# A change to a kernel

A Trainium2 kernel in raw Bass. Each change is traced through the code before it is run; then its result is given, and at the end why.

## The inputs

From the reference program:

~~~python
kernel_name = 'mk_adaln_d2_jaxref_r8_e32f8c'
~~~

The reference program's inputs, by name, type and shape:

~~~text
L0_attn_x: float32 [16, 256, 128]
L0_attn_Wq: float32 [128, 128]
L0_attn_bq: float32 [128]
L0_attn_gq: float32 [128]
L0_attn_betaq: float32 [128]
L0_attn_Wk: float32 [128, 128]
L0_attn_bk: float32 [128]
L0_attn_gk: float32 [128]
L0_attn_betak: float32 [128]
L0_attn_Wv: float32 [128, 128]
L0_attn_bv: float32 [128]
L0_attn_gv: float32 [128]
L0_attn_betav: float32 [128]
L0_attn_Wfq: float32 [128, 128]
L0_attn_bfq: float32 [128]
L0_attn_Wfk: float32 [128, 128]
L0_attn_bfk: float32 [128]
L0_attn_ga: float32 [128]
L0_attn_ba: float32 [128]
L0_attn_W1: float32 [128, 512]
L0_attn_b1: float32 [512]
L0_attn_W2: float32 [512, 128]
L0_attn_b2: float32 [128]
L0_ffn_Wqkv: float32 [6, 128, 3072]
L0_ffn_q_scale: float32 [6, 64]
L0_ffn_k_scale: float32 [6, 64]
L0_ffn_Wo: float32 [6, 1024, 128]
L0_ffn_ln_g: float32 [6, 128]
L0_ffn_ln_b: float32 [6, 128]
L0_ffn_W1: float32 [6, 128, 682]
L0_ffn_b1: float32 [6, 682]
L0_ffn_W2: float32 [6, 341, 128]
L0_ffn_b2: float32 [6, 128]
L0_c: float32 [16, 128]
L0_wmod: float32 [128, 768]
L1_attn_Wq: float32 [128, 1024]
L1_attn_Wkv: float32 [128, 128]
L1_attn_Wout: float32 [1024, 128]
L1_attn_bout: float32 [128]
L1_attn_rel_emb: float32 [32, 16]
L1_ffn_w1: float32 [128, 512]
L1_ffn_b1: float32 [512]
L1_ffn_w2: float32 [512, 128]
L1_ffn_b2: float32 [128]
L1_c: float32 [16, 128]
L1_wmod: float32 [128, 768]
~~~

## The kernel

This version passes the check below. Parts that the changes do not touch are left out, as marked.

~~~python
import concourse.bass as bass
from concourse import mybir
from contextlib import ExitStack
F32 = mybir.dt.float32
BF16 = mybir.dt.bfloat16
F32R = mybir.dt.float32r
ALU = mybir.AluOpType
ACT = mybir.ActivationFunctionType
AX = mybir.AxisListType
D = 128
NB = 16
SEQ = 256
TOK = NB * SEQ
GRP = 512
NGRP = TOK // GRP
SPG = GRP // SEQ
TPG = GRP // D
HEADS = 16
HD = 64
INNER = HEADS * HD
# ... lines 21 to 24 left out
GLU = int(D * 4 * 2 / 3)
GCH = 3
GW = -(-GLU // GCH)
WIN = 32
KEYS = 2 * WIN
# ... lines 30 to 34 left out
def three_passes(nc, out, lhs, rhs, start=True, stop=True):
    nc.tensor.matmul(out, lhs[0], rhs[0], start=start, stop=False)
    nc.tensor.matmul(out, lhs[0], rhs[1], start=False, stop=False)
    return nc.tensor.matmul(out, lhs[1], rhs[0], start=False, stop=stop)
# ... lines 39 to 48 left out
def window_attention(nc, layer, g, w):
    yT, ident, identb, maskb = g.yT, g.ident, g.identb, g.maskb
    HG = HEADS // 2
    PR = HG // 2
    UPS = 4
    UPL = UPS * NB
    WPT = 128 // WIN
    VW = HD + 1
    VDMA = [16 * 8, 16 * 8, 16 * 10, 16 * 10]
    with ExitStack() as ctx:
        sb = lambda n, s, d=F32: ctx.enter_context(nc.sbuf_tensor("wa_" + n, s, d))
        ps = lambda n, *s: ctx.enter_context(nc.psum_tensor("wa_" + n, [128, *s, 512], F32))
# ... lines 61 to 68 left out
        xp = [sb(f"x{n}", [128, SEQ], F32R) for n in ("high", "low")]
# ... lines 70 to 78 left out
        qT = sb("qT", [128, 2, PR, 128])
        kT = sb("kT", [128, 2, PR, WIN + SEQ])
        vt = sb("vt", [128, UPS, 2, PR, VW])
        vv = sb("vv", [128, UPS, WPT, PR, VW])
        pb = sb("pb", [128, 2, PR, 2, KEYS])
        pT = sb("pT", [128, 2, PR, 128])
        nm = sb("nm", [128, 2, 2, PR])
        rs = sb("rs", [128, 2, PR])
        on = sb("on", [128, 2, PR, 2, HD])
        oT = sb("oT", [128, 2, HEADS // 2, 128])
        PJ = [ps("pj0"), ps("pj1")]
        TA, TB = ps("ta"), ps("tb")
        SC, OB = ps("sc", 2), ps("ob", 2)
# ... lines 92 to 94 left out
            def was(self, lag):
                return UPS * self.lead + self.k >= lag
            def has(self, lag):
                return self.was(lag) and (not self.tail or self.k < lag)
            def count(self, per, lag, r):
                here = layer * (UPL * per) + (per * (UPS * self.lead + self.k - lag) + r)
                return here if self.loop is None else here + self.loop * (UPS * per)
# ... lines 102 to 113 left out
            def par(self, lag):
                return (self.k - lag) % 2
            def ring(self, lag):
                return (self.k - lag) % UPS
# ... lines 118 to 446 left out
    def __init__(self, at, loop=None, step=1, base=0):
        self.at, self.loop, self.step, self.base = at, loop, step, base
        self.par = at % 2
    def count(self, per, r, lag=0):
        n = self.base + (per * (self.at - lag) + r)
        return n if self.loop is None else n + self.loop * (per * self.step)
    def has(self, lag):
        return self.loop is not None and self.at >= 1 or self.at >= lag
# ... lines 455 to 457 left out
    def cols(self, start=0, size=GRP):
        if self.loop is None:
            return slice(self.at * GRP + start, self.at * GRP + start + size)
        return bass.ds(self.loop * (GRP * self.step) + (self.at * GRP + start), size)
    def seq(self, q):
        if self.loop is None:
            return slice(self.at * SPG + q, self.at * SPG + q + 1)
        return bass.ds(self.loop * (SPG * self.step) + (self.at * SPG + q), 1)
# ... lines 466 to 469 left out
    def turn(t, loop=None):
        for name, lag in order:
# ... lines 472 to 480 left out
def ring_wait(eng, sem, grp, per, lag=2):
# ... lines 482 to 484 left out
def layernorm_modulate(nc, tag, g, dst, scale, bias, from_dram=None):
    with ExitStack() as ctx:
        sb = lambda n, s, d=F32: ctx.enter_context(nc.sbuf_tensor(tag + n, s, d))
        ps = lambda n: ctx.enter_context(nc.psum_tensor(tag + n, [128, GRP], F32))
        sem = phase_semaphores(nc, ctx, tag)
        src = sb("src", [128, 2, TPG, D])
# ... lines 491 to 495 left out
        TA = [ps("ta0"), ps("ta1")]
# ... lines 497 to 504 left out
                def _(sp):
                    tokens = from_dram.rearrange("b (t p) f -> p (b t) f", p=128)
                    def front(u):
                        ring_wait(sp, normed, u, 1)
                        ring_wait(sp, turned, u, 1)
                        t = slice(u.at * TPG, (u.at + 1) * TPG) if u.loop is None else bass.ds(
                            u.loop * (2 * TPG) + u.at * TPG, TPG)
                        sp.dma_start(src[:, u.par], tokens[:, t, :]).then_inc(src_ready[u.par], 16)
                    skewed(sp, LN_ORDER, {"front": front})
# ... lines 514 to 558 left out
            def _(pool):
                def front(u):
                    pool.wait_ge(aggr, u.count(1, 1))
                    nc.gpsimd.tensor_tensor(rstd[:, u.par, :], mv[:, u.par, :, 1], g.eps[:, 0:TPG], ALU.add).then_inc(varp, 1)
                    pool.wait_ge(varp, u.count(1, 1))
                    nc.gpsimd.tensor_tensor(rstd[:, u.par, :], rstd[:, u.par, :], g.mhalf[:, 0:TPG],
                                            ALU.pow).then_inc(rstd_done, 1)
                skewed(pool, LN_ORDER, {"stats": front})
# ... lines 567 to 585 left out
    sb = lambda n, s, d=F32: ctx.enter_context(nc.sbuf_tensor("lw_" + n, s, d))
# ... lines 587 to 596 left out
    xs, loaded = g.lw.xs, g.wa_sems.xs_ready
# ... lines 598 to 600 left out
    fs, loaded = g.lw.fs, g.gm_sems.fs_ready
# ... lines 602 to 611 left out
    lw, loaded = g.lw, g.wa_sems.gated_loaded
# ... lines 613 to 623 left out
def first_attention_weights(nc, g, w):
    with ExitStack() as ctx:
        sem = phase_semaphores(nc, ctx, "fw_")
        loaded, high, pads = sem("loaded"), sem("high"), sem("pads")
        with nc.Block() as block:
            @block.sync
            def _(sp):
                attention_weights_load(sp, 0, g, w, loaded)
                sp.wait_ge(pads, 1)
                shifted_sequence_load(sp, g, 0)
            @block.vector
            def _(dve):
                nc.vector.memset(g.lw.xs[:, 0:1], 0.0)
                nc.vector.memset(g.lw.fs[:, :], 0.0).then_inc(pads, 1)
                full, (hi, lo) = g.lw.wqkv_full, g.lw.wqkv
                dve.wait_ge(loaded, 48)
                nc.vector.tensor_copy(hi[:, :, :], full[:, :, :]).then_inc(high, 1)
                dve.wait_ge(high, 1)
                nc.vector.tensor_tensor(lo[:, :, :], full[:, :, :], hi[:, :, :].bitcast(F32), ALU.subtract)
GM_SEMS = ("w_next", "w_high", "xn_parts", "fs_ready", "fs_turned", "stats", "aggr", "varp", "rstd", "normed", "xn_turned",
           "xn_out", "gate_done", "a_done", "gelu_done", "act_done", "down_done", "y_out")
def gated_mlp(nc, layer, g, w):
    yT, ident = g.yT, g.ident
    with ExitStack() as ctx:
        sb = lambda n, s, d=F32: ctx.enter_context(nc.sbuf_tensor("gm_" + n, s, d))
        ps = lambda n: ctx.enter_context(nc.psum_tensor("gm_" + n, [128, GRP], F32))
# ... lines 650 to 658 left out
        xp = [sb(f"x{n}", [128, GRP], F32R) for n in ("high", "low")]
        gl = sb("gl", [128, 2, GRP])
        hid = sb("hid", [128, 2, GRP])
        TA, TB, Y = ps("ta"), ps("tb"), ps("y")
# ... lines 663 to 682 left out
        with nc.Block() as block:
            @block.sync
            def _(sp):
                attention_weights_load(sp, (layer + 1) % DEPTH, g, w, s.w_next)
                with sp.Fori(0, NGRP - 1) as loop:
                    u = L(1, loop)
                    sp.wait_ge(s.fs_turned, u.n(1, 1, 1))
                    shifted_group_load(sp, g, u)
                sp.wait_ge(s.y_out, L(0).n(1, 1))
                shifted_sequence_load(sp, g, 0)
            @block.tensor
            def _(pe):
# ... lines 695 to 736 left out
            def _(act):
                def norm(u):
# ... lines 739 to 741 left out
                    nc.scalar.activation(xnT[:, :], TB[:, :], ACT.Identity, bias=vec[:, 1:2],
                                         scale=vec[:, 0:1]).then_inc(s.xn_out, 1)
# ... lines 744 to 748 left out
                def multiply(u, turn_later, norm_next, split_next):
                    for j in range(GCH):
# ... lines 751 to 753 left out
                        nc.scalar.activation(gl[0:r, j % 2, :], GT[j % 2][0:r, :], ACT.Gelu,
                                             bias=b1[0:r, 1, j:j + 1]).then_inc(s.gelu_done, 1)
# ... lines 756 to 760 left out
            def _(dve):
                rows = TA[:, :].rearrange("p (t f) -> p t f", t=TPG)
# ... lines 763 to 807 left out
            def _(pool):
                WCOLS = 3 * INNER // (NGRP - 2)
                full, hi, lo = (x[:, :, :].rearrange("p t n -> p (t n)") for x in (g.lw.wqkv_full, *g.lw.wqkv))
                def split_weights(u):
                    here = slice((u.at - 1) * WCOLS, u.at * WCOLS) if u.loop is None else bass.ds(u.loop * WCOLS, WCOLS)
# ... lines 813 to 832 left out
def linear_attention(nc, g, w):
    yT, ident = g.yT, g.ident
    with ExitStack() as ctx:
        sb = lambda n, s, d=F32: ctx.enter_context(nc.sbuf_tensor("la_" + n, s, d))
        ps = lambda n: ctx.enter_context(nc.psum_tensor("la_" + n, [128, GRP], F32))
# ... lines 838 to 863 left out
        nm = sb("nm", [HEADS, SPG])
# ... lines 865 to 885 left out
        with nc.Block() as block:
            @block.sync
            def _(sp):
                for n, v in enumerate((w.Wq, w.Wk, w.Wv)):
                    sp.dma_start(wqkv[:, n, :], v).then_inc(s.loaded, 16)
                for n, v in enumerate((w.Wfq, w.Wfk)):
                    sp.dma_start(wf[:, n, :], v).then_inc(s.loaded, 16)
                for n, v in enumerate((w.bq, w.bk, w.bv, w.gq, w.betaq, w.gk, w.betak, w.bfq, w.bfk, w.ga, w.ba)):
                    sp.dma_start(vec[:, n:n + 1], v.unsqueeze(1)).then_inc(s.loaded, 16)
                for n, v in enumerate((w.gv, w.betav)):
                    sp.dma_start(gvb[:, n, :], v.unsqueeze(0).broadcast_to((128, D))).then_inc(s.loaded, 16)
                for dst, v in ((hmask, w.c_hmask), (hsel, w.c_hsel), (hprobe, w.c_hprobe), (hselT, w.c_hselT)):
                    sp.dma_start(dst[:, :], v).then_inc(s.loaded, 16)
            ALL_LOADED = 16 * 22
            @block.tensor
            def _(pe):
# ... lines 902 to 975 left out
            def _(act):
                act.wait_ge(s.loaded, ALL_LOADED)
                nc.scalar.activation(pk0[:, :], vec[:, 8:9], ACT.Tanh).then_inc(s.pk0_t, 1)
                def project(u):
                    ring_wait(act, s.rowed, u, 3, 1)
                    for n in range(3):
                        act.wait_ge(s.projected, u.count(3, n + 1))
                        nc.scalar.activation(col[:, n, :], A[n][:, :], ACT.Identity,
                                             bias=vec[:, n:n + 1]).then_inc(s.col_out, 1)
                def to_cols(u):
# ... lines 986 to 988 left out
                    for q in range(SPG):
                        nc.scalar.activation(qk[:, u.par, 0, q * SEQ:(q + 1) * SEQ], A[2][:, q * SEQ:(q + 1) * SEQ],
                                             ACT.Identity, bias=vec[:, 4:5], scale=vec[:, 3:4],
                                             accum_out=qsum[:, u.par, q:q + 1]).then_inc(s.qk_out, 1)
                    act.wait_ge(s.coled, u.count(2, 2))
                    nc.scalar.activation(qk[:, u.par, 1, :], A[3][:, :], ACT.Identity, bias=vec[:, 6:7],
                                         scale=vec[:, 5:6]).then_inc(s.qk_out, 1)
                def feature(u):
                    ring_wait(act, s.num_done, u, 2, 1)
                    for n in range(2):
                        act.wait_ge(s.phi_done, u.count(2, n + 1))
                        nc.scalar.activation(phi[:, n, :], B[n][:, :], ACT.Tanh,
                                             bias=vec[:, 7 + n:8 + n]).then_inc(s.tanh_done, 1)
                    act.wait_ge(s.nm_done, u.count(1, 1))
                    ring_wait(act, s.sct_turned, u, 1, 1)
                    for q in range(SPG):
                        nc.scalar.activation(ex[:, q, :], B[2][0:HEADS, q * SEQ:(q + 1) * SEQ], ACT.Exp,
                                             bias=nm[:, q:q + 1], accum_out=tot[:, q:q + 1])
                    nc.scalar.activation(z0[:, :], nm[:, :], ACT.Exp).then_inc(s.exp_done, 1)
                def finish(u):
                    act.wait_ge(s.an_turned, u.count(1, 1))
                    nc.scalar.activation(aT[:, u.cols()], B[1][:, :], ACT.Identity, bias=vec[:, 10:11],
                                         scale=vec[:, 9:10]).then_inc(s.a_out, 1)
                skewed(act, LA_ORDER, {"project": project, "to_cols": to_cols, "feature": feature, "finish": finish})
            @block.vector
            def _(dve):
# ... lines 1015 to 1049 left out
                def weigh(u):
# ... lines 1051 to 1058 left out
                    nc.vector.tensor_tensor(ex[:, :, :], ex[:, :, :], rc[:, :].unsqueeze(2).broadcast_to(
                        (HEADS, SPG, SEQ)), ALU.mult).then_inc(s.ex_done, 1)
# ... lines 1061 to 1071 left out
                def sum_(u):
# ... lines 1073 to 1075 left out
                    nc.vector.scalar_tensor_tensor(out=ks[:, :], in0=sct[:, TPG * HEADS:TPG * HEADS + SPG],
                                                   scalar=pk0[:, 0:1], in1=kv[:, :, D], op0=ALU.mult,
                                                   op1=ALU.add).then_inc(s.ks_done, 1)
# ... lines 1079 to 1084 left out
                def divide(u):
# ... lines 1086 to 1093 left out
                    nc.vector.reciprocal(dn[:, :, :], dn[:, :, :]).then_inc(s.rdn_done, 1)
                    dve.wait_ge(s.rdn_done, u.count(1, 1))
                    for q in range(SPG):
                        nc.vector.tensor_tensor(
# ... lines 1098 to 1100 left out
                            ALU.mult).then_inc(s.ao_done, 1)
# ... lines 1102 to 1110 left out
                def finish(u):
# ... lines 1112 to 1117 left out
                    nc.vector.tensor_tensor(yT[:, u.cols()], yT[:, u.cols()], aT[:, u.cols()], ALU.add).then_inc(s.y_out, 1)
# ... lines 1119 to 1121 left out
            def _(pool):
                pool.wait_ge(s.loaded, ALL_LOADED)
                pool.wait_ge(s.pads, 1)
                def to_rows(u):
                    pool.wait_ge(s.aggr, u.count(1, 1))
                    nc.gpsimd.tensor_tensor(rstd[:, :], mv[:, :, 1], g.eps[:, 0:3 * TPG], ALU.add).then_inc(s.varp, 1)
                    pool.wait_ge(s.varp, u.count(1, 1))
                    nc.gpsimd.tensor_tensor(rstd[:, :], rstd[:, :], g.mhalf[:, 0:3 * TPG], ALU.pow).then_inc(s.rstd_done, 1)
                def to_cols(u):
                    pool.wait_ge(s.normed, u.count(3, 3))
                    ring_wait(pool, s.kv_done, u, 1)
                    nc.gpsimd.tensor_tensor(vt[:, u.par, :, 0:D], row[:, 2, :, :], gvb[:, 0, :].unsqueeze(1).broadcast_to(
                        (128, TPG, D)), ALU.mult).then_inc(s.vt_scaled, 1)
                    pool.wait_ge(s.vt_scaled, u.count(1, 1))
                    nc.gpsimd.tensor_tensor(vt[:, u.par, :, 0:D], vt[:, u.par, :, 0:D], gvb[:, 1, :].unsqueeze(
                        1).broadcast_to((128, TPG, D)), ALU.add).then_inc(s.vt_ready, 1)
                def divide(u):
                    pool.wait_ge(s.aggr2, u.count(1, 1))
                    nc.gpsimd.tensor_tensor(rstd2[:, :], mv2[:, :, 1], g.eps[:, 0:TPG], ALU.add).then_inc(s.varp2, 1)
# ... lines 1141 to 1144 left out
def plain_mlp(nc, tag, g, src, w1_d, b1_d, w2_d, b2_d, gate, skip=None, out_d=None):
    xT, ident = g.xT, g.ident
    with ExitStack() as ctx:
        sb = lambda n, s, d=F32: ctx.enter_context(nc.sbuf_tensor(tag + n, s, d))
        ps = lambda n: ctx.enter_context(nc.psum_tensor(tag + n, [128, GRP], F32))
# ... lines 1150 to 1155 left out
        sm = sb("sm", [128, 2, GRP])
        xo = sb("xo", [128, 2, GRP])
        rows = sb("rows", [128, 2, TPG, D])
# ... lines 1159 to 1161 left out
        loaded, up_done, gelu_done, down_done, sum_done, x_out, turned, row_out = map(sem, (
            "loaded", "up_done", "gelu_done", "down_done", "sum_done", "x_out", "turned", "row_out"))
        stored = [sem("stored0"), sem("stored1")]
        order = [("up", 0), ("down", 1)] + ([("turn", 1)] if out_d is None else [("turn", 2)])
        with nc.Block() as block:
            @block.sync
            def _(sp):
                sp.dma_start(w1[:, :], w1_d).then_inc(loaded, 16)
                for j in range(MCH):
                    sp.dma_start(b1[:, j:j + 1], b1_d[j * 128:(j + 1) * 128].unsqueeze(1)).then_inc(loaded, 16)
                sp.dma_start(w2[:, :, :], w2_d.rearrange("(j p) n -> p j n", p=128)).then_inc(loaded, 16)
                sp.dma_start(b2[:, :], b2_d.unsqueeze(1)).then_inc(loaded, 16)
                if out_d is not None:
                    tokens = out_d.rearrange("b (t p) f -> p (b t) f", p=128)
                    def turn(u):
# ... lines 1177 to 1179 left out
                        sp.dma_start(tokens[:, t, :], rows[:, u.par]).then_inc(stored[u.par], 16)
                    skewed(sp, order, {"turn": turn})
                    for sem_ in stored:
                        sp.wait_ge(sem_, 16 * (NGRP // 2))
            @block.tensor
            def _(pe):
# ... lines 1186 to 1199 left out
                def turn(u):
                    pe.wait_ge(x_out, u.count(1, 1))
# ... lines 1202 to 1207 left out
                if out_d is not None:
# ... lines 1209 to 1211 left out
            def _(act):
                act.wait_ge(loaded, 16 * (3 + MCH))
                def up(u):
                    ring_wait(act, down_done, u, 1)
                    for j in range(MCH):
                        act.wait_ge(up_done, u.count(MCH, j + 1))
                        nc.scalar.activation(hid[:, u.par, j, :], H[j][:, :], ACT.Gelu,
                                             bias=b1[:, j:j + 1]).then_inc(gelu_done, 1)
                skewed(act, order, {"up": up})
            @block.vector
            def _(dve):
                dve.wait_ge(loaded, 16 * (3 + MCH))
                def down(u):
                    dve.wait_ge(down_done, u.count(1, 1))
                    ring_wait(dve, x_out, u, 1)
                    if skip is None:
                        nc.vector.tensor_scalar(sm[:, u.par, :], Y[u.par][:, :], b2[:, 0:1], None,
                                                ALU.add).then_inc(sum_done, 1)
                    else:
                        nc.vector.scalar_tensor_tensor(out=sm[:, u.par, :], in0=Y[u.par][:, :], scalar=b2[:, 0:1],
                                                       in1=skip[:, u.cols()], op0=ALU.add,
                                                       op1=ALU.add).then_inc(sum_done, 1)
                    dve.wait_ge(sum_done, u.count(1, 1))
                    if out_d is not None:
                        ring_wait(dve, turned, u, 1)
                    for q in range(SPG):
                        here = u.cols(q * SEQ, SEQ)
                        to = xT[:, here] if out_d is None else xo[:, u.par, q * SEQ:(q + 1) * SEQ]
                        last = nc.vector.scalar_tensor_tensor(
                            out=to, in0=sm[:, u.par, q * SEQ:(q + 1) * SEQ], scalar=gate[:, u.seq(q)],
                            in1=xT[:, here], op0=ALU.mult, op1=ALU.add)
                    last.then_inc(x_out, 1)
                def turn(u):
                    dve.wait_ge(turned, u.count(1, 1))
                    if u.at >= 2 or u.loop is not None:
                        dve.wait_ge(stored[u.par], Group(u.at - 2, u.loop, 2).turns(16))
                    nc.vector.tensor_copy(rows[:, u.par].rearrange("p t f -> p (t f)"), R[u.par][:, :]).then_inc(row_out, 1)
                steps = {"down": down}
                if out_d is not None:
                    steps["turn"] = turn
                skewed(dve, order, steps)
class PairSlot:
    UPS = HEADS // 2
    def __init__(self, k, loop=None, tail=False):
        self.k, self.loop = k, loop
        self.tail = tail
        self.lead = NB if tail else 1 if loop is not None else 0
    def has(self, lag):
        u = self.k - lag
        return u >= 0 if self.lead == 0 else u < 0 if self.tail else True
    def was(self, lag):
        return self.lead > 0 or self.k >= lag
    def count(self, per, lag, r):
        here = per * (self.UPS * self.lead + self.k - lag) + r
        return here if self.loop is None else here + self.loop * (self.UPS * per)
    def seqs(self, per, lag, r):
        here = per * (self.lead + (self.k - lag) // self.UPS) + r
        return here if self.loop is None else here + self.loop * per
    def cols(self, lag):
        first = (self.lead + (self.k - lag) // self.UPS) * SEQ
        return slice(first, first + SEQ) if self.loop is None else bass.ds(self.loop * SEQ + first, SEQ)
    def seq(self, lag):
        first = self.lead + (self.k - lag) // self.UPS
        return slice(first, first + 1) if self.loop is None else bass.ds(self.loop + first, 1)
    def pair(self, lag):
# ... lines 1277 to 1292 stand in the diff
        hot = sb("hot", [BUCKETS, SPAN])
        ones = sb("ones", [1, HEADS])
        off = sb("off", [1, SPAN])
        swap = sb("swap", [128, 128])
        dist = sb("dist", [HEADS, SPAN])
        hank = sb("hank", [128, HEADS, SEQ])
# ... lines 1299 to 1345 stand in the diff
                nc.tensor.matmul(PY[0:HEADS, 0:SPAN], emb[:, :], hot[:, :], start=True, stop=False)
                nc.tensor.matmul(PY[0:HEADS, 0:SPAN], ones[:, :], off[:, :], start=False, stop=True).then_inc(s.dist_mm, 1)
                pe.wait_ge(s.spread, 16)
                for n in range(HEADS // 2):
                    if n >= 2:
                        pe.wait_ge(s.swap_out, n - 1)
# ... lines 1352 to 1433 stand in the diff
            def _(act):
# ... lines 1435 to 1482 stand in the diff
                    nc.vector.tensor_copy(bias[:, 2 * n:2 * n + 2, 0:128], two[:, :, 128:256])
# ... lines 1484 to 1518 stand in the diff
        sb = lambda n, s, d=F32: ctx.enter_context(nc.sbuf_tensor("md_" + n, s, d))
        sem = phase_semaphores(nc, ctx, "md_")
        c = sb("c", [NB, 2, D])
        e = sb("e", [NB, 2, D])
        cT = sb("cT", [128, 2, NB])
        wm = sb("wm", [128, 2, 6 * D])
        raw = sb("raw", [128, 2, 6, NB])
        sg = sb("sg", [128, 2, 2, NB])
        pc = ctx.enter_context(nc.psum_tensor("md_pc", [128, 512], F32))
        pm = ctx.enter_context(nc.psum_tensor("md_pm", [128, 512], F32))
        names = "loaded exp_done plus inv silu turned cT_out mod_done raw_out sign mag ready consts bf".split()
        s = type("Sems", (), {n: sem(n) for n in names})
        with nc.Block() as block:
            @block.sync
            def _(sp):
                for l in range(2):
                    sp.dma_start(c[:, l, :], w.c[l]).then_inc(s.loaded, 16)
                    sp.dma_start(wm[:, l, :], w.wmod[l]).then_inc(s.loaded, 16)
                sp.dma_start(g.ident[:, :], w.c_ident).then_inc(s.loaded, 16)
                sp.dma_start(g.band[:, :, :], w.c_band.rearrange("t p k -> p t k")).then_inc(s.loaded, 16)
                sp.dma_start(g.cbase[:, :, :, :], w.c_cbase.rearrange("t p j d -> p t j d")).then_inc(s.loaded, 16)
                sp.dma_start(g.sbase[:, :, :, :], w.c_sbase.rearrange("t p j d -> p t j d")).then_inc(s.loaded, 16)
            @block.scalar
            def _(act):
                act.wait_ge(s.loaded, 128)
                nc.scalar.activation(e[:, :, :], c[:, :, :], ACT.Exp, scale=-1.0).then_inc(s.exp_done, 1)
            @block.vector
            def _(dve):
                nc.vector.memset(g.mhalf[:, :], -0.5)
                nc.vector.memset(g.zero, 0.0)
                nc.vector.memset(g.eps[:, :], EPS).then_inc(s.consts, 1)
                dve.wait_ge(s.loaded, 128)
                nc.vector.tensor_copy(g.identb[:, :], g.ident[:, :])
                nc.vector.tensor_copy(g.maskb[:, :, :, :], g.band[:, :, :].unsqueeze(2).broadcast_to(
                    (128, 2, HEADS // 4, KEYS))).then_inc(s.bf, 1)
                dve.wait_ge(s.exp_done, 1)
                nc.vector.tensor_scalar(e[:, :, :], e[:, :, :], 1.0, None, ALU.add).then_inc(s.plus, 1)
                dve.wait_ge(s.plus, 1)
                nc.vector.reciprocal(e[:, :, :], e[:, :, :]).then_inc(s.inv, 1)
                dve.wait_ge(s.inv, 1)
                nc.vector.tensor_tensor(c[:, :, :], c[:, :, :], e[:, :, :], ALU.mult).then_inc(s.silu, 1)
                dve.wait_ge(s.turned, 1)
                nc.vector.tensor_copy(cT[:, :, :], pc[:, 0:2 * NB].rearrange("p (l b) -> p l b", l=2)).then_inc(s.cT_out, 1)
                dve.wait_ge(s.mod_done, 1)
                nc.vector.tensor_copy(raw[:, :, :, :], pm[:, 0:12 * NB].rearrange(
# ... lines 1564 to 1566 left out
                nc.vector.tensor_scalar(g.mod[:, :, 1::3, :], raw[:, :, 1::3, :], 1.0, None, ALU.add)
                nc.vector.tensor_scalar(sg[:, :, :, :], raw[:, :, 2::3, :], 0.0, 2.0, ALU.is_ge, ALU.mult).then_inc(s.sign, 1)
                nc.vector.tensor_scalar(g.mod[:, :, 2::3, :], raw[:, :, 2::3, :], -1.0, None, ALU.mult).then_inc(s.mag, 1)
# ... lines 1570 to 1574 left out
                nc.vector.tensor_scalar(sg[:, :, :, :], sg[:, :, :, :], -1.0, None, ALU.add).then_inc(s.sign, 1)
                dve.wait_ge(s.sign, 2)
                dve.wait_ge(s.mag, 3)
                nc.vector.tensor_tensor(g.mod[:, :, 2::3, :], raw[:, :, 2::3, :], sg[:, :, :, :], ALU.mult).then_inc(s.ready, 1)
            @block.tensor
            def _(pe):
                pe.wait_ge(s.silu, 1)
                for l in range(2):
                    last = nc.tensor.transpose(pc[:, l * NB:(l + 1) * NB], c[:, l, :], g.ident[0:NB, 0:NB])
                last.then_inc(s.turned, 1)
                pe.wait_ge(s.cT_out, 1)
                for l in range(2):
                    for j in range(6):
                        at = (l * 6 + j) * NB
                        last = nc.tensor.matmul(pm[:, at:at + NB], wm[:, l, j * D:(j + 1) * D], cT[:, l, :], start=True, stop=True)
                last.then_inc(s.mod_done, 1)
def build(nc, a, out):
    with ExitStack() as ctx:
        sb = lambda n, s, d=F32: ctx.enter_context(nc.sbuf_tensor(n, s, d))
        g = type("Shared", (), dict(
            xT=sb("xT", [128, TOK]), yT=sb("yT", [128, TOK]),
            ident=sb("ident", [128, 128]), identb=sb("identb", [128, 128], BF16),
            band=sb("band", [128, 2, KEYS]), maskb=sb("maskb", [128, 2, HEADS // 4, KEYS], BF16),
            cbase=sb("cbase", [128, 2, 2, HD]), sbase=sb("sbase", [128, 2, 2, HD]),
            zero=sb("zero", [128, 1])[:, :], mhalf=sb("mhalf", [128, HEADS]), eps=sb("eps", [128, HEADS]), mod=sb("mod", [128, 2, 6, NB])))
# ... lines 1600 to 1627 left out
def gated_residual(nc, g, gate):
    done = nc.alloc_semaphore("gr_done")
    with nc.Block() as block:
        @block.vector
        def _(dve):
            with dve.Fori(0, NB) as b:
                cols = bass.ds(b * SEQ, SEQ)
                nc.vector.scalar_tensor_tensor(out=g.xT[:, cols], in0=g.yT[:, cols], scalar=gate[:, bass.ds(b, 1)],
                                               in1=g.xT[:, cols], op0=ALU.mult, op1=ALU.add).then_inc(done, 1)
            dve.wait_ge(done, NB)
def shape_constants():
# ... lines 1639 to 1643 left out
    first = band & ((r >= WIN) | (k >= WIN))
# ... lines 1645 to 1651 left out
    scale = np.tile(base_scale[None, :] ** power[:, None], (1, 2)).astype(f)
# ... lines 1653 to 1682 left out
~~~

## The check

Each version is built for the chip and then run in the instruction-level simulator with its race detector on. The run must end, and the outputs must be finite and agree with the reference within bounds. A version can fail by a data race, a semaphore race, a deadlock, NaN or inf, wrong values, a read of memory that it has not written, or a refusal by the build. The simulator fills memory that was never written with NaN and refuses most reads of bytes that still belong to an earlier tile. The race detector takes semaphore waits and drains, with what follows from them, as order. Queue order serves between TensorE's matmuls and transposes, except in the row-tile case below; on another engine it does not order a compute instruction's write after an earlier compute instruction's read, whatever the distance. It also counts as data races, when nothing orders them, two engines on one PSUM bank and 32-partition quadrant, reads included; two matmuls from different row tiles of one tiling mode into one bank and quadrant; and two Pool instructions in which different Q7 cores both read or both write the same 16 partitions, the cores being counted from each operand's start partition. A wait on an engine's compute instruction covers its earlier compute instructions. Most reads of SBUF or PSUM bytes last written under another tensor's name are refused, padding included.

## Change 1, to the kernel above

~~~diff
--- before.py
+++ after.py
@@ -1277,16 +1277,21 @@
         return (self.k - lag) % self.UPS
     def par(self, lag):
         return (self.k - lag) % 2
+    def ring(self, lag):
+        return (self.k - lag) % 4
 def multiquery_attention(nc, g, w):
     xT, hT, ident = g.xT, g.yT, g.ident
     SPAN = 384
+    BLOCKS = [slice(0, 128), slice(128, 384)]
     with ExitStack() as ctx:
         sb = lambda n, s, d=F32: ctx.enter_context(nc.sbuf_tensor("mq_" + n, s, d))
         ps = lambda n: ctx.enter_context(nc.psum_tensor("mq_" + n, [128, 512], F32))
         sem = phase_semaphores(nc, ctx, "mq_")
         wq = sb("wq", [128, INNER])
+        wqp = [sb("wq_" + n, [128, INNER], F32R) for n in ("high", "low")]
+        hp = [sb("h_" + n, [128, TOK], F32R) for n in ("high", "low")]
         wkk = sb("wkk", [128, 2, HD])
-        wv = sb("wv", [128, 2, HD])
+        wv = sb("wv", [128, HD])
         wout = sb("wout", [128, HEADS // 2, D])
         bout = sb("bout", [128, 1])
         emb = sb("emb", [BUCKETS, HEADS])
@@ -1299,47 +1304,58 @@
         bias = sb("bias", [128, HEADS, SPAN])
         qT = sb("qT", [128, 2, SEQ])
         kT = sb("kT", [128, SEQ])
-        vT = sb("vT", [128, SEQ])
-        vv = sb("vv", [128, 2, HD + 1])
-        pb = sb("pb", [128, 2, 2, SPAN])
-        nm = sb("nm", [128, 2, 2, 2])
+        vv = sb("vv", [128, 2, HD])
+        pb = sb("pb", [128, 4, 2, SPAN])
+        nm = sb("nm", [128, 4, 2, 2])
+        sm = sb("sm", [128, 4, 2, 2])
+        rs = sb("rs", [128, 2, 2])
         pT = sb("pT", [128, 2, 2, SPAN])
-        rs = sb("rs", [128, 2, 2])
-        on = sb("on", [128, 2, 2, 2, HD])
         oT = sb("oT", [128, 2, SEQ])
         yo = sb("yo", [128, SEQ])
         tick = sb("tick", [128, 2])
         SC = [ps("sc0"), ps("sc1")]
         TR = [ps("tr0"), ps("tr1")]
-        PV, PQ, PO, PY = ps("pv"), ps("pq"), ps("po"), ps("py")
-        names = ("loaded dist_mm dist_out stored spread swapped swap_out pads ones q_done k_out q_out vT_done vT_out v_turned "
-                 "v_out score_done max_done exp_done p_turned p_out pv_done rs_done norm_done o_turned o_out "
+        PQ, PV, PO, PY = ps("pq"), ps("pv"), ps("po"), ps("py")
+        names = ("loaded dist_mm dist_out stored spread swapped swap_out wq_split h_split q_done k_out q_out "
+                 "v_done v_out score_done max_done exp_done rs_done norm_done p_turned p_out pv_done o_out "
                  "y_done yo_done x_out").split()
         s = type("Sems", (), {n: sem(n) for n in names})
-        NLOAD = 12
+        NLOAD = 11
         def run(eng, slot):
             for k in range(8):
                 slot(PairSlot(k))
             with eng.Fori(0, NB - 1) as loop:
                 for k in range(8):
                     slot(PairSlot(k, loop))
-            for k in range(5):
+            for k in range(6):
                 slot(PairSlot(k, tail=True))
         with nc.Block() as block:
             @block.sync
             def _(sp):
                 for dst, src in ((emb[:, :], w.rel_emb), (hot[:, :], w.c_hot), (off[:, :], w.c_off), (swap[:, :], w.c_swap),
                                  (wq[:, :], w.Wq), (wkk[:, 0, :], w.Wkv[:, 0:HD]), (wkk[:, 1, :], w.Wkv[:, 0:HD]),
-                                 (wv[:, 0, :], w.Wkv[:, HD:2 * HD]), (wv[:, 1, :], w.Wkv[:, HD:2 * HD]),
+                                 (wv[:, :], w.Wkv[:, HD:2 * HD]),
                                  (wout[:, :, :], w.Wout.rearrange("(j p) n -> p j n", p=128)),
                                  (bout[:, :], w.bout.unsqueeze(1)), (ones[:, :], w.c_ones)):
                     sp.dma_start(dst, src).then_inc(s.loaded, 16)
                 sp.wait_ge(s.dist_out, 1)
                 sp.dma_start(w.scratch, dist[:, :]).then_inc(s.stored, 16)
                 sp.wait_ge(s.stored, 16)
-                src = w.scratch[:, 0:SEQ].unsqueeze(0)
                 sp.dma_start(hank[:, :, :], bass.AP(tensor=w.scratch.tensor, offset=0,
                                                     ap=[[1, 128], [SPAN, HEADS], [1, SEQ]])).then_inc(s.spread, 16)
+            @block.gpsimd
+            def _(pool):
+                zero = lambda n: g.zero.broadcast_to((128, n))
+                pool.wait_ge(s.loaded, 16 * NLOAD)
+                nc.gpsimd.tensor_tensor(wqp[0][:, :], wq[:, :], zero(INNER), ALU.add).then_inc(s.wq_split, 1)
+                pool.wait_ge(s.wq_split, 1)
+                nc.gpsimd.tensor_tensor(wqp[1][:, :], wq[:, :], wqp[0][:, :].bitcast(F32), ALU.subtract).then_inc(s.wq_split, 1)
+                with pool.Fori(0, NB) as n:
+                    here = bass.ds(n * SEQ, SEQ)
+                    nc.gpsimd.tensor_tensor(hp[0][:, here], hT[:, here], zero(SEQ), ALU.add).then_inc(s.h_split, 1)
+                    pool.wait_ge(s.h_split, n * 2 + 1)
+                    nc.gpsimd.tensor_tensor(hp[1][:, here], hT[:, here], hp[0][:, here].bitcast(F32),
+                                            ALU.subtract).then_inc(s.h_split, 1)
             @block.tensor
             def _(pe):
                 pe.wait_ge(s.loaded, 16 * NLOAD)
@@ -1352,82 +1368,68 @@
                     nc.tensor.matmul(SC[n % 2][:, :], swap[:, :], hank[:, 2 * n:2 * n + 2, :].rearrange(
                         "p a b -> p (a b)"), start=True, stop=True).then_inc(s.swapped, 1)
                 pe.wait_ge(s.swap_out, HEADS // 2)
-                pe.wait_ge(s.ones, 1)
+                pe.wait_ge(s.wq_split, 2)
                 def slot(u):
+                    if u.has(4):
+                        pe.wait_ge(s.norm_done, u.count(1, 4, 1))
+                        for e in range(2):
+                            if u.was(5):
+                                pe.wait_ge(s.p_out, u.count(2, 5, e + 1))
+                            for c in range(3):
+                                last = nc.tensor.transpose(TR[e][:, c * 128:(c + 1) * 128],
+                                                           pb[:, u.ring(4), e, c * 128:(c + 1) * 128], ident[:, :])
+                            last.then_inc(s.p_turned, 1)
                     if u.has(0):
                         if u.was(1):
                             pe.wait_ge(s.q_out, u.count(1, 1, 1))
                         if u.k == 0:
+                            pe.wait_ge(s.h_split, u.seqs(2, 0, 2))
                             nc.tensor.matmul(PQ[:, SEQ:2 * SEQ], wkk[:, :, :].rearrange("p a b -> p (a b)"),
                                              hT[:, u.cols(0)], start=True, stop=True)
                         elif u.k == 1:
                             pe.wait_ge(s.k_out, u.seqs(1, 1, 1))
-                        nc.tensor.matmul(PQ[:, 0:SEQ], wq[:, u.k * 128:(u.k + 1) * 128], hT[:, u.cols(0)],
-                                         start=True, stop=True).then_inc(s.q_done, 1)
+                        three_passes(nc, PQ[:, 0:SEQ], [x[:, u.k * 128:(u.k + 1) * 128] for x in wqp],
+                                     [x[:, u.cols(0)] for x in hp]).then_inc(s.q_done, 1)
+                    if u.has(5):
+                        if u.k == 5:
+                            pe.wait_ge(s.v_out, u.seqs(1, 5, 1))
+                        if u.was(6):
+                            pe.wait_ge(s.o_out, u.count(1, 6, 1))
+                        pe.wait_ge(s.p_out, u.count(2, 5, 2))
+                        for e in range(2):
+                            nc.tensor.matmul(PV[64 * e:64 * e + 64, 0:SEQ], vv[:, 0, :], pT[:, u.par(5), e, 0:SEQ],
+                                             start=True, stop=False)
+                        for e in range(2):
+                            last = nc.tensor.matmul(PV[64 * e:64 * e + 64, 128:SEQ], vv[:, 1, :],
+                                                    pT[:, u.par(5), e, SEQ:SPAN], start=False, stop=True)
+                        last.then_inc(s.pv_done, 1)
                     if u.has(1):
                         pe.wait_ge(s.q_out, u.count(1, 1, 1))
                         if u.k == 1:
                             pe.wait_ge(s.k_out, u.seqs(1, 1, 1))
-                        for e in range(2):
-                            if u.was(2):
-                                pe.wait_ge(s.max_done, u.count(2, 2, e + 1))
-                            r = slice(64 * e, 64 * e + 64)
-                            nc.tensor.matmul(SC[e][:, 0:128], qT[r, u.par(1), 0:128], kT[r, 0:128], start=True, stop=True)
-                            nc.tensor.matmul(SC[e][:, 128:384], qT[r, u.par(1), 128:256], kT[r, :], start=True,
+                        if u.was(2):
+                            pe.wait_ge(s.max_done, u.count(2, 2, 2))
+                        rows = [slice(64 * e, 64 * e + 64) for e in range(2)]
+                        for r, out in zip(rows, SC):
+                            nc.tensor.matmul(out[:, 0:128], qT[r, u.par(1), 0:128], kT[r, 0:128], start=True, stop=True)
+                        for r, out in zip(rows, SC):
+                            nc.tensor.matmul(out[:, 128:384], qT[r, u.par(1), 128:256], kT[r, :], start=True,
                                              stop=True).then_inc(s.score_done, 1)
-                    if u.has(2):
-                        for e in range(2):
-                            pe.wait_ge(s.exp_done, u.count(2, 2, e + 1))
-                            if u.was(3):
-                                pe.wait_ge(s.p_out, u.count(2, 3, e + 1))
-                            for c in range(3):
-                                last = nc.tensor.transpose(TR[e][:, c * 128:(c + 1) * 128],
-                                                           pb[:, u.par(2), e, c * 128:(c + 1) * 128], ident[:, :])
-                            last.then_inc(s.p_turned, 1)
-                    if u.has(3):
-                        if u.k == 3:
-                            pe.wait_ge(s.v_out, u.seqs(1, 3, 1))
-                        if u.was(4):
-                            pe.wait_ge(s.norm_done, u.count(1, 4, 1))
-                        for e in range(2):
-                            pe.wait_ge(s.p_out, u.count(2, 3, e + 1))
-                            p = pT[:, u.par(3), e, :]
-                            o = [(2 * e + t) * (HD + 1) for t in range(2)]
-                            nc.tensor.matmul(PV[:, o[0]:o[0] + HD + 1], p[:, 0:128], vv[:, 0, :], start=True, stop=True)
-                            nc.tensor.matmul(PV[:, o[1]:o[1] + HD + 1], p[:, 128:256], vv[:, 0, :], start=True, stop=False)
-                            last = nc.tensor.matmul(PV[:, o[1]:o[1] + HD + 1], p[:, 256:384], vv[:, 1, :], start=False, stop=True)
-                        last.then_inc(s.pv_done, 1)
-                    if u.k == 0 and u.has(0):
-                        if u.was(5):
-                            pe.wait_ge(s.o_out, u.count(1, 5, 1))
-                        nc.tensor.matmul(PO[:, SEQ:2 * SEQ], wv[:, :, :].rearrange("p a b -> p (a b)"), hT[:, u.cols(0)], start=True,
-                                         stop=True).then_inc(s.vT_done, 1)
-                    if u.k == 2 and u.has(2) and not u.tail:
-                        pe.wait_ge(s.vT_out, u.seqs(1, 2, 1))
-                        if u.was(5):
-                            pe.wait_ge(s.o_out, u.count(1, 5, 1))
+                    if u.k == 2 and not u.tail:
+                        if u.was(8):
+                            pe.wait_ge(s.v_out, u.seqs(1, 8, 1))
                         for t in range(2):
-                            last = nc.tensor.transpose(PO[:, SEQ + t * 128:SEQ + (t + 1) * 128], vT[:, t * 128:(t + 1) * 128],
-                                                       ident[:, :])
-                        last.then_inc(s.v_turned, 1)
-                    if u.has(4):
-                        pe.wait_ge(s.norm_done, u.count(1, 4, 1))
-                        if u.was(5):
-                            pe.wait_ge(s.o_out, u.count(1, 5, 1))
-                        if u.k == 0 and not u.tail:
-                            pe.wait_ge(s.vT_out, u.seqs(1, 0, 1))
-                        if u.k in (2, 4) and not u.tail:
-                            pe.wait_ge(s.v_out, u.seqs(1, u.k, 1))
-                        for t in range(2):
-                            last = nc.tensor.transpose(PO[:, t * 128:(t + 1) * 128], on[:, u.par(4), t, :, :].rearrange(
-                                "p e d -> p (e d)"), ident[:, :])
-                        last.then_inc(s.o_turned, 1)
-                    if u.has(5):
-                        j = u.pair(5)
-                        pe.wait_ge(s.o_out, u.count(1, 5, 1))
+                            c0 = u.cols(0)
+                            first = c0.start + t * 128 if u.loop is None else u.loop * SEQ + (u.lead * SEQ + t * 128)
+                            cols = slice(first, first + 128) if u.loop is None else bass.ds(first, 128)
+                            last = nc.tensor.matmul(PO[:, t * HD:(t + 1) * HD], hT[:, cols], wv[:, :], start=True, stop=True)
+                        last.then_inc(s.v_done, 1)
+                    if u.has(6):
+                        j = u.pair(6)
+                        pe.wait_ge(s.o_out, u.count(1, 6, 1))
                         if j == 0 and not (u.lead == 0):
-                            pe.wait_ge(s.yo_done, u.seqs(1, 5, 0))
-                        last = nc.tensor.matmul(PY[:, 0:SEQ], wout[:, j, :], oT[:, u.par(5), :], start=(j == 0), stop=(j == 7))
+                            pe.wait_ge(s.yo_done, u.seqs(1, 6, 0))
+                        last = nc.tensor.matmul(PY[:, 0:SEQ], wout[:, j, :], oT[:, u.par(6), :], start=(j == 0), stop=(j == 7))
                         last.then_inc(s.y_done, 1)
                 run(pe, slot)
             @block.scalar
@@ -1435,48 +1437,38 @@
                 act.wait_ge(s.dist_mm, 1)
                 nc.scalar.activation(dist[:, :], PY[0:HEADS, 0:SPAN], ACT.Copy).then_inc(s.dist_out, 1)
                 def slot(u):
-                    if u.has(0):
-                        act.wait_ge(s.q_done, u.count(1, 0, 1))
-                        if u.was(2):
-                            act.wait_ge(s.score_done, u.count(2, 2, 2))
-                        nc.scalar.activation(qT[:, u.par(0), :], PQ[:, 0:SEQ], ACT.Copy,
-                                             scale=-HD ** -0.5).then_inc(s.q_out, 1)
-                        if u.k == 0:
-                            if u.was(1):
-                                act.wait_ge(s.score_done, u.count(2, 1, 2))
-                            nc.scalar.activation(kT[:, :], PQ[:, SEQ:2 * SEQ], ACT.Copy).then_inc(s.k_out, 1)
-                    if u.has(1):
+                    if u.has(4):
                         for e in range(2):
-                            for t in range(2):
-                                c = slice(0, 128) if t == 0 else slice(128, 384)
-                                act.wait_ge(s.max_done, u.count(2, 1, e + 1))
-                                last = nc.scalar.activation(pb[:, u.par(1), e, c], pb[:, u.par(1), e, c], ACT.Exp,
-                                                            bias=nm[:, u.par(1), e, t:t + 1], scale=-1.0)
-                            last.then_inc(s.exp_done, 1)
+                            act.wait_ge(s.p_turned, u.count(2, 4, e + 1))
+                            if u.was(6):
+                                act.wait_ge(s.pv_done, u.count(1, 6, 1))
+                            nc.scalar.activation(pT[:, u.par(4), e, :], TR[e][:, 0:SPAN], ACT.Copy).then_inc(s.p_out, 1)
                     if u.has(2):
                         for e in range(2):
-                            act.wait_ge(s.p_turned, u.count(2, 2, e + 1))
-                            if u.was(4):
-                                act.wait_ge(s.pv_done, u.count(1, 4, 1))
-                            nc.scalar.activation(pT[:, u.par(2), e, :], TR[e][:, 0:SPAN], ACT.Copy).then_inc(s.p_out, 1)
+                            act.wait_ge(s.max_done, u.count(2, 2, e + 1))
+                            for t, c in enumerate(BLOCKS):
+                                last = nc.scalar.activation(pb[:, u.ring(2), e, c], pb[:, u.ring(2), e, c], ACT.Exp,
+                                                            bias=nm[:, u.ring(2), e, t:t + 1], scale=-1.0,
+                                                            accum_out=sm[:, u.ring(2), e, t:t + 1])
+                            last.then_inc(s.exp_done, 1)
                     if u.k == 0 and u.has(0):
-                        act.wait_ge(s.vT_done, u.seqs(1, 0, 1))
-                        nc.scalar.activation(vT[:, :], PO[:, SEQ:2 * SEQ], ACT.Copy).then_inc(s.vT_out, 1)
-                    if u.k == 2 and not u.tail:
-                        act.wait_ge(s.v_turned, u.seqs(1, 2, 1))
-                        if u.was(3):
-                            act.wait_ge(s.pv_done, u.count(1, 3, 1))
-                        nc.scalar.activation(vv[:, :, 0:HD], PO[:, SEQ:2 * SEQ].rearrange(
-                            "p (t d) -> p t d", t=2)[:, :, 0:HD], ACT.Copy).then_inc(s.v_out, 1)
-                    if u.has(4):
-                        act.wait_ge(s.o_turned, u.count(1, 4, 1))
-                        if u.was(6):
-                            act.wait_ge(s.y_done, u.count(1, 6, 1))
-                        nc.scalar.activation(oT[:, u.par(4), :], PO[:, 0:SEQ], ACT.Copy).then_inc(s.o_out, 1)
+                        act.wait_ge(s.q_done, u.count(1, 0, 1))
+                        if u.was(1):
+                            act.wait_ge(s.score_done, u.count(2, 1, 2))
+                        act.wait_ge(s.q_out, u.count(1, 0, 1))
+                        nc.scalar.activation(kT[:, :], PQ[:, SEQ:2 * SEQ], ACT.Copy).then_inc(s.k_out, 1)
+                    if u.has(5):
+                        act.wait_ge(s.pv_done, u.count(1, 5, 1))
+                        if u.was(7):
+                            act.wait_ge(s.y_done, u.count(1, 7, 1))
+                        nc.scalar.activation(oT[:, u.par(5), :], PV[:, 0:SEQ], ACT.Copy).then_inc(s.o_out, 1)
+                    if u.k == 4 and not u.tail:
+                        act.wait_ge(s.v_done, u.seqs(1, 4, 1))
+                        nc.scalar.activation(vv[:, :, :], PO[:, 0:2 * HD].rearrange("p (t d) -> p t d", t=2),
+                                             ACT.Copy).then_inc(s.v_out, 1)
                 run(act, slot)
             @block.vector
             def _(dve):
-                nc.vector.memset(vv[:, :, HD:HD + 1], 1.0).then_inc(s.ones, 1)
                 for n in range(HEADS // 2):
                     dve.wait_ge(s.swapped, n + 1)
                     two = SC[n % 2][:, :].rearrange("p (a b) -> p a b", a=2)
@@ -1484,35 +1476,39 @@
                     nc.vector.tensor_copy(bias[:, 2 * n:2 * n + 2, 128:384], two).then_inc(s.swap_out, 1)
                 dve.wait_ge(s.swap_out, HEADS // 2)
                 def slot(u):
+                    if u.has(0):
+                        dve.wait_ge(s.q_done, u.count(1, 0, 1))
+                        if u.was(2):
+                            dve.wait_ge(s.score_done, u.count(2, 2, 2))
+                        nc.vector.tensor_scalar(qT[:, u.par(0), :], PQ[:, 0:SEQ], -HD ** -0.5, None,
+                                                ALU.mult).then_inc(s.q_out, 1)
+                    if u.has(3):
+                        dve.wait_ge(s.exp_done, u.count(2, 3, 2))
+                        nc.vector.reciprocal(rs[:, :, :], sm[:, u.ring(3), :, :]).then_inc(s.rs_done, 1)
+                        dve.wait_ge(s.rs_done, u.count(1, 3, 1))
+                        for e in range(2):
+                            for t, c in enumerate(BLOCKS):
+                                last = nc.vector.tensor_scalar(pb[:, u.ring(3), e, c], pb[:, u.ring(3), e, c],
+                                                               rs[:, e, t:t + 1], None, ALU.mult)
+                        last.then_inc(s.norm_done, 1)
                     if u.has(1):
                         for e in range(2):
                             h = 2 * u.pair(1) + e
                             dve.wait_ge(s.score_done, u.count(2, 1, e + 1))
-                            if u.was(3):
-                                dve.wait_ge(s.p_turned, u.count(2, 3, e + 1))
+                            if u.was(5):
+                                dve.wait_ge(s.p_turned, u.count(2, 5, e + 1))
                             nc.vector.memset(tick[:, e:e + 1], 0.0)
-                            for t in range(2):
-                                c = slice(0, 128) if t == 0 else slice(128, 384)
+                            for t, c in enumerate(BLOCKS):
                                 last = nc.vector.tensor_tensor_reduce(
-                                    out=pb[:, u.par(1), e, c], in0=SC[e][:, c], in1=bias[:, h, c], scale=1.0,
-                                    scalar=3e38, op0=ALU.add, op1=ALU.min, accum_out=nm[:, u.par(1), e, t:t + 1])
+                                    out=pb[:, u.ring(1), e, c], in0=SC[e][:, c], in1=bias[:, h, c], scale=1.0,
+                                    scalar=3e38, op0=ALU.add, op1=ALU.min, accum_out=nm[:, u.ring(1), e, t:t + 1])
                             last.then_inc(s.max_done, 1)
-                    if u.has(3):
-                        ov = PV[:, 0:4 * (HD + 1)].rearrange("p (e t d) -> p e t d", e=2, t=2)
-                        dve.wait_ge(s.pv_done, u.count(1, 3, 1))
-                        nc.vector.reciprocal(rs[:, :, :], ov[:, :, :, HD]).then_inc(s.rs_done, 1)
-                        dve.wait_ge(s.rs_done, u.count(1, 3, 1))
-                        if u.was(5):
-                            dve.wait_ge(s.o_turned, u.count(1, 5, 1))
-                        nc.vector.tensor_tensor(on[:, u.par(3)].rearrange("p t e d -> p e t d"), ov[:, :, :, 0:HD],
-                                                rs[:, :, :].unsqueeze(3).broadcast_to((128, 2, 2, HD)),
-                                                ALU.mult).then_inc(s.norm_done, 1)
-                    if u.has(5) and u.pair(5) == 7:
-                        dve.wait_ge(s.y_done, u.count(1, 5, 1))
-                        nc.vector.tensor_scalar(yo[:, :], PY[:, 0:SEQ], bout[:, 0:1], w.gate[:, u.seq(5)], ALU.add,
+                    if u.has(6) and u.pair(6) == 7:
+                        dve.wait_ge(s.y_done, u.count(1, 6, 1))
+                        nc.vector.tensor_scalar(yo[:, :], PY[:, 0:SEQ], bout[:, 0:1], w.gate[:, u.seq(6)], ALU.add,
                                                 ALU.mult).then_inc(s.yo_done, 1)
-                        dve.wait_ge(s.yo_done, u.seqs(1, 5, 1))
-                        nc.vector.tensor_tensor(xT[:, u.cols(5)], xT[:, u.cols(5)], yo[:, :], ALU.add).then_inc(s.x_out, 1)
+                        dve.wait_ge(s.yo_done, u.seqs(1, 6, 1))
+                        nc.vector.tensor_tensor(xT[:, u.cols(6)], xT[:, u.cols(6)], yo[:, :], ALU.add).then_inc(s.x_out, 1)
                 run(dve, slot)
 def modulation(nc, g, w):
     with ExitStack() as ctx:
~~~

### Trace

1. The hunks in order.
- `PairSlot` gains `ring`, modulo 4. `BLOCKS` holds two column slices.
- SBUF: `wqp` and `hp` (F32R pairs), a narrower `wv`, and `vv` without its ones column; `vT` and `on` go. `pb`, `nm` and the new `sm` have 4 slots. `rs` stays `[128, 2, 2]`, one buffer.
- PSUM keeps eight banks. Semaphores `wq_split`, `h_split` and `v_done` are new. `NLOAD` becomes 11, and the tail runs 6 slots.
- Sync: one `wv` load instead of two. A Pool block splits `wq` and `hT`.
- TensorE: lags 4, 0, 5, 1, V, 6. V goes through `PO`, and PV is written already transposed.
- ScalarE: lags 4, 2, kT, 5, vv. The exp gains `accum_out`.
- VectorE: lags 0 (`qT`), 3 (normalise `pb` before the transpose), 1 (score plus bias) and 6.

2. Load count. The list is emb, hot, off, swap, wq, wkk twice, wv, wout, bout, ones: 11. It equals `NLOAD`.

3. Space. The additions are hp 32 KiB, wqp 8 KiB, and pb growing from 6 to 12 KiB. The named large tensors are xT 16, yT 16, hank 16, bias 24, hp 32, wqp 8, wq 4, wout 4, pb 12 and pT 6: 138 KiB. The phase's own smaller ones add about 12 KiB. Nothing printed comes near 208 KiB.

4. Pool split. `g.zero` is written in `modulation` under its own name. `wqp[0]` is written with `wq_split` 1 and waited for before the subtract. In the loop, n=0 waits for 1, n=1 for 3, n=15 for 31; one engine makes all increments, in order. Every operand starts at partition 0, so core and partitions agree. TensorE waits `u.seqs(2, 0, 2)`: 2 for sequence 0, 4 for loop 0 (lead 1), 32 for loop 14. Both halves are therefore written before `three_passes`. All operands are in SBUF, as GpSimd requires.

5. Does the K matmul in `PQ` collide with Q's three passes? K (columns 256:512) is one complete matmul. Q's first pass then clears bits, not data, and its next two accumulate, which agrees with the Trainium skill on PSUM accumulation. VectorE reads columns 0:256 after `q_done`. ScalarE reads K only after `act.wait_ge(s.q_out, u.count(1, 0, 1))`. At k=1 TensorE waits `k_out` before its next write. No two engines overlap in that bank.

6. PV. `e=0` writes partitions 0-63 and `e=1` writes 64-127; both contract 128 rows, so no row tiles differ. The first matmul of each e covers columns 0:256 with `start=True`. The second adds onto 128:256 with `start=False`, where the bits are set. `pT` columns 0:256 are keys 0-127 for both query halves; 256:384 are keys 128-255 for the second half. The values are right, and rows 64e+d match `wout`'s order. ScalarE reads after `pv_done`; TensorE rewrites after `o_out` of lag 6.

7. Scores. The two row tiles write different banks, `SC[0]` and `SC[1]`. The Trainium skill on the tensor engine says matmuls complete in order, so `score_done` 1 belongs to e=0. The combined `max_done` wait (2, 2, 2) frees both banks.

8. V. TensorE writes `PO` at k=2; ScalarE copies at k=4, after `v_done`. Before overwriting `vv` it has passed `pv_done` of lag 5, which at k=4 is pair 7 of the previous sequence. PV at k=5 waits `v_out`: sequence + 1. `was(8)` is false in the first sequence, and later the wait is for the previous sequence's copy. This closes.

9. Rings of four. VectorE writes pair i at lag 1 over pair i-4, after `p_turned` of lag 5, which is i-4. That implies norm, exp and the read of `nm`. `sm` of pair i is written after `max_done` of i, and VectorE's reciprocal of i-4 is earlier on that queue, so it is covered.

10. Deadlock. TensorE slot k needs norm of k-4, done in VectorE slot k-1, which needs exp of k-4 from ScalarE slot k-2, which needs max from VectorE slot k-3. PV in slot k needs `p_out` from ScalarE slot k-1. Every dependency points to an earlier slot, or to an earlier place in the same one. The tail has lag 6 at k=0..5, ending on pair 7. No cycle.

11. The single `rs`. In slot k, VectorE writes it by `nc.vector.reciprocal(rs[:, :, :], sm[:, u.ring(3), :, :])`. Four `tensor_scalar` instructions then read `rs[:, e, t:t + 1]`, the last with `norm_done`. The next slot's reciprocal overwrites it. By the check's rule, VectorE queue order does not order a write after an earlier read. Does a wait bring `norm_done` of the preceding pair back to VectorE?
- With `has(0)` true: slot k begins with `dve.wait_ge(s.q_done, u.count(1, 0, 1))`. TensorE slot k passed `pe.wait_ge(s.norm_done, u.count(1, 4, 1))`, pair k-4, before that Q matmul. The reciprocal is for pair k-3, so the preceding reads (k-4) are ordered. At k=3 of the first sequence there are no earlier reads. Slot 4 onward and the loop close.

12. The tail has no `has(0)`, so that wait is gone. Number the last sequence's pairs 0-7.
- Loop slot 7: VectorE norm of pair 4 reads `rs`, then handles scores of pair 6. Its waits there are `score_done` of 6 and `p_turned` of 2. TensorE slot 7 had waited only for `norm_done` of 3 before those scores.
- Tail slot 0: the first VectorE wait is `exp_done` of pair 5, then `rs` is written. ScalarE made that exp in slot 7, after `p_turned` of 3 (hence norm 3) and `max_done` of 5. VectorE issued `max_done` of 5 in slot 6, before norm 4 in slot 7. Neither covers norm 4.
- `dve.wait_ge(s.rs_done, ...)` of pair 4 covers the reciprocal, not the reads after it. `max_done` of 6 would cover them, but `exp_done` of 5 does not depend on it.
So the reciprocal of pair 5 is unordered after the reads of pair 4.

13. Tail slots 1 and 2 repeat it. Before reciprocal 6, `score_done` of 7 implies norm 4 and `exp_done` of 6 implies `max_done` of 6; norm 5 came after that. Before reciprocal 7, `exp_done` of 7 implies `max_done` of 7, issued before norm 6. The removed code had its order from `pv_done`, whose TensorE side waited `norm_done` of the preceding pair, in the tail too.

14. Remaining place: `yo`. Its rewrite a sequence later follows `y_done`, which stands behind later `norm_done` waits, so the earlier read is covered.

15. Weighing. Values, counts, banks and progress close. The one fault is the write-after-read on `rs` in the drain-out slots, present on any schedule because no semaphore chain carries the order. The forecast is a data race in SBUF between `tensor_scalar` reads of `rs` and the next reciprocal, first at tail slot 0. What remains uncertain is whether the loop's exit, whose code is not shown, adds order; slots 1 and 2 lie beyond it anyway.

Verdict before the run: it fails with a data race (chance of passing: 12 in 100).

### Result

The version was refused by the build.

~~~text
AssertionError: a register-held lhsT / LDWEIGHTS address is not supported with float32 operands
  line 1359, in multiquery_attention: @block.tensor
  line 1434, in _: run(pe, slot)
  line 1329, in run: slot(PairSlot(k, loop))
  line 1425, in slot: last = nc.tensor.matmul(PO[:, t * HD:(t + 1) * HD], hT[:, cols], wv[:, :], start=True, stop=True)
~~~

## Trying a fix

The build refuses a stationary operand that is float32 and addressed through a register. The trace stops at `slot(PairSlot(k, loop))`: there `cols` is `bass.ds(first, 128)`, and change 1 put `hT[:, cols]` first in the V matmul. The static slots pass; the K matmul has its register-held `hT` as the moving operand. No other printed matmul of this phase has a register-held stationary operand. The repair needs a float32 copy of the sequence at a fixed address. VectorE can make it at k=0: the `q_done` wait there follows the previous V matmuls, and TensorE waits for that slot's `q_out` before V, so no semaphore is added. The refusal hid the `rs` race of steps 12 and 13; a wait for the preceding `norm_done` supplies that order.

~~~diff
--- before.py
+++ after.py
@@ -1305,4 +1305,5 @@
         qT = sb("qT", [128, 2, SEQ])
         kT = sb("kT", [128, SEQ])
+        hv = sb("hv", [128, SEQ])
         vv = sb("vv", [128, 2, HD])
         pb = sb("pb", [128, 4, 2, SPAN])
@@ -1420,8 +1421,6 @@
                             pe.wait_ge(s.v_out, u.seqs(1, 8, 1))
                         for t in range(2):
-                            c0 = u.cols(0)
-                            first = c0.start + t * 128 if u.loop is None else u.loop * SEQ + (u.lead * SEQ + t * 128)
-                            cols = slice(first, first + 128) if u.loop is None else bass.ds(first, 128)
-                            last = nc.tensor.matmul(PO[:, t * HD:(t + 1) * HD], hT[:, cols], wv[:, :], start=True, stop=True)
+                            last = nc.tensor.matmul(PO[:, t * HD:(t + 1) * HD], hv[:, t * 128:(t + 1) * 128], wv[:, :],
+                                                    start=True, stop=True)
                         last.then_inc(s.v_done, 1)
                     if u.has(6):
@@ -1481,8 +1480,12 @@
                         if u.was(2):
                             dve.wait_ge(s.score_done, u.count(2, 2, 2))
+                        if u.k == 0:
+                            nc.vector.tensor_copy(hv[:, :], hT[:, u.cols(0)])
                         nc.vector.tensor_scalar(qT[:, u.par(0), :], PQ[:, 0:SEQ], -HD ** -0.5, None,
                                                 ALU.mult).then_inc(s.q_out, 1)
                     if u.has(3):
                         dve.wait_ge(s.exp_done, u.count(2, 3, 2))
+                        if u.was(4):
+                            dve.wait_ge(s.norm_done, u.count(1, 4, 1))
                         nc.vector.reciprocal(rs[:, :, :], sm[:, u.ring(3), :, :]).then_inc(s.rs_done, 1)
                         dve.wait_ge(s.rs_done, u.count(1, 3, 1))
~~~

Both V matmuls now take fixed slices of `hv`, so the refusal should go; the register-held address moves to a VectorE read, a form that the `xT` update already uses. The added `norm_done` wait counts only the preceding pair, already issued on VectorE, so it adds order without a cycle. `hv` costs 1 KiB per partition, the size of the removed `vT`. The remaining risk is a further fault that the refusal hid; none shows in the printed chains. Chance of passing: 80 in 100.

The patched version passed the check.

The run confirms that the build accepts `hv` as stationary operand and that the check passes; the patched version was not run on a chip. The patch cures the refusal and keeps V direct, giving up 1 KiB and one VectorE copy per sequence. The `norm_done` wait was not tested alone, and where `has(0)` holds, `q_done` already gives its order. `hT[:, cols]` was not "first" but the second argument, after the output. The copy was also not the only repair: the removed form, with `wv` stationary and `vT` transposed afterwards, also builds.

## Why change 1 failed

The rule comes from the build's message: float32 weights need an address fixed when the kernel is built. The moving operand may be indexed by the loop, as the K matmul of the passing versions shows. Before the change, `wv` was the stationary operand and `hT[:, u.cols(0)]` the moving one. The transposes that followed read fixed columns of `vT`, so no float32 weight address depended on the loop.

On a chip. The build refuses this version, so no program exists and nothing reaches a chip.

The trace in hindsight. Step 8 went wrong. It checked only the semaphores around `PO` and `vv`, and closed without asking whether `hT[:, cols]` is legal as the stationary operand. Step 1 wrote "V goes through `PO`" and missed that `hT` had changed places with `wv`.

The print showed the difference: `bass.ds(first, 128)` in the loop branch, and this phase's other loop-indexed TensorE operands, `hT[:, u.cols(0)]` and the `hp` slices, all in the moving place. The weights `wqp`, `wkk` and `wout` take slices fixed at build time.

Step 15 was then wrong to call the `rs` overwrite "the one fault" and to forecast a data race: the version failed, but by a refusal of the build. Steps 11 to 13 follow a chain that does lack a wait in the tail. The build stopped before any simulation, so that race was never shown by a run. In the patched version `dve.wait_ge(s.norm_done, u.count(1, 4, 1))` orders the preceding pair's reads before each reciprocal.

To carry over. For every float32 matmul inside a dynamic loop, and above all where a change swaps its operands, check whether the address of the stationary operand is held in a register; the build refuses that for float32, even if the unrolled slots pass.
